# Graph transformer layer with neighbour averaging, linear attention and routed experts

A Trainium2 kernel in Tile, and a series of changes to it. Each change is traced through the code, then its result is given.

The kernel handles 625 node rows as five tiles of up to 128 and writes most operands as a high part plus a low part, so that `ts_half` forms each product from three matmuls accumulated in PSUM. Large weights come through `Stream`, which loads them on the sync queue and, outside the overflow loop, splits them on the scalar engine and the vector or GpSimd engine into `wts` tiles with three slots per tag. Large activations rotate through six `big` slots, scratch through five `tmp` slots, and every accumulator through the eight banks of tag `ps`. Rare cases run in conditional blocks: a recount of the adjacency, low-part corrections, and a loop over overflow expert blocks; two of these blocks end with `hold(accs)`, which adds zero products to the accumulators open around them. Ordering comes from the tracked reads and writes of each tile, with some instructions kept explicitly in program order.

## The inputs

The reference program's inputs, by name, type and shape:

~~~text
x: float32 [625, 1024]
src: int32 [20000]
dst: int32 [20000]
L0_gnn_W_self0: float32 [1024, 1024]
L0_gnn_W_neigh0: float32 [1024, 1024]
L0_gnn_b0: float32 [1024]
L0_gnn_W_self1: float32 [1024, 1024]
L0_gnn_W_neigh1: float32 [1024, 1024]
L0_gnn_b1: float32 [1024]
L0_mix_Wq: float32 [1024, 1024]
L0_mix_Wk: float32 [1024, 1024]
L0_mix_Wv: float32 [1024, 1024]
L0_mix_Wo: float32 [1024, 1024]
L0_mix_bo: float32 [1024]
L0_ffn_router_w: float32 [1024, 8]
L0_ffn_w1: float32 [8, 1024, 1024]
L0_ffn_w2: float32 [8, 1024, 1024]
L0_ffn_shared_gate_up: float32 [1024, 2048]
L0_ffn_shared_down: float32 [1024, 1024]
L0_ffn_shared_gate_w: float32 [1024, 1]
~~~

## The kernel

This version passes the check below. Parts that the changes do not touch are left out, as marked.

~~~python
from contextlib import ExitStack
import concourse.bass as bass
import concourse.tile as tile
from concourse import mybir
from concourse.bass import ds
from concourse._compat import with_exitstack
from concourse.masks import make_identity
F32 = mybir.dt.float32
F32R = mybir.dt.float32r
F16 = mybir.dt.float16
BF16 = mybir.dt.bfloat16
I32 = mybir.dt.int32
U32 = mybir.dt.uint32
AF = mybir.ActivationFunctionType
ALU = mybir.AluOpType
AX = mybir.AxisListType
N = 625
T = 128
NT = -(-N // T)
NP = N + 1
D = 1024
KT = D // 128
XP = NT * T
E = 20000
NG = 10
ET = 125
CH = E // (ET * NG)
EP = E // (2 * ET)
WIN = 128
SPAN = NP + WIN
BITS = 5
HW = 313
RING = 40
NE = 8
CAPS = (224, 224, 224, 160, 160, 160, 128, 128)
WIDE = 6
REG = sum(CAPS)
OVB = 8
ROWS = REG + OVB * 128
SPARE = NT * T - N
ALL = ROWS + -(-2 * SPARE // 32) * 32
TURNED = [(half, 2 * g + u) for g in range(2) for half in range(2) for u in range(2)]
RANKS = (0, 1, 2, 6, 3, 4, 5, 7)
WARM = 20
MORE = 3
PARTS = ((0, 314), (314, 312))
EPS = 1e-5
MAGIC = 1.5 * 2.0 ** 23
def rows(t):
    return slice(0, min(T, N - t * T))
def cols(t):
    return slice(t * T, min((t + 1) * T, N))
def pieces(t):
    n = min(T, N - t * T)
    m = n // 16 * 16
    return [(slice(t * T + a, t * T + b), slice(a, b)) for a, b in ((0, m), (m, n)) if b > a]
@with_exitstack
def gps_layer(ctx: ExitStack, tc: tile.TileContext, x, src, dst,
# ... lines 59 to 61 left out
    const = ctx.enter_context(tc.tile_pool(name="const", bufs=1))
    big = ctx.enter_context(tc.tile_pool(name="big", bufs=6))
    wts = ctx.enter_context(tc.tile_pool(name="wts", bufs=3))
    tmp = ctx.enter_context(tc.tile_pool(name="tmp", bufs=5))
    small = ctx.enter_context(tc.tile_pool(name="small", bufs=4))
    psum = ctx.enter_context(tc.tile_pool(name="psum", bufs=8, space=bass.MemoryType.PSUM))
    dram = ctx.enter_context(tc.tile_pool(name="dram", bufs=1, space=bass.MemoryType.DRAM))
    def slot_t(name, dt=F32R):
        t = big.tile([128, KT, XP], dt, name=name, tag="big")
        return t
    def slot_n(name, dt=F32):
        t = big.tile([128, NT, D], dt, name=name, tag="big")
        return t
    def bank(name="ps"):
        return psum.tile([128, 512], F32, name=name, tag="ps")
    def split(srcap, hi, lo, eng=None, order=lambda ins: ins):
        return (order(nc.scalar.copy(hi, srcap)), order((eng or nc.vector).tensor_sub(lo, srcap, hi.bitcast(F32))))
    class Stream:
        def __init__(self, ahead, pair=None):
            self.pair, self.one, self.ready = pair, None, []
            self.todo, self.loaded, self.ahead, self.raw = [], 0, ahead, {}
            self.used = 0
            self.stop, self.more = None, None
        def add(self, ap):
            self.todo.append(ap)
        def load(self, upto):
            while self.loaded < min(upto, len(self.todo), self.stop or upto):
                ap = self.todo[self.loaded]
                if callable(ap):
                    ap = self.todo[self.loaded] = ap()
                if self.one is not None:
                    r = self.one
                elif self.more is not None and self.loaded % 2:
                    r = self.more.tile([128, D], F32, name="wmore", tag="wmore", bufs=MORE)
                else:
                    r = wts.tile([128, D], F32, name="wraw", tag="wraw")
                v = r.rearrange("p (a b) -> p a b", b=ap.shape[2])
                dma = nc.sync.dma_start(v, ap)
                if self.loaded < 3:
                    tc.keep_in_program_order(dma)
                self.raw[self.loaded] = r
                self.loaded += 1
        def next(self, eng=None, **order):
            if self.ready:
                return self.ready.pop(0)
            i = self.used
            self.used += 1
            self.load(max(i + self.ahead, i + 1))
            ap = self.todo[i]
            r = self.raw.pop(i)
            if self.pair is not None:
                hi, lo = self.pair[:, i % 2, 0, :], self.pair[:, i % 2, 1, :]
            else:
                hi = wts.tile([128, D], F32R, name="whi", tag="whi")
                lo = wts.tile([128, D], F32R, name="wlo", tag="wlo")
            split(r, hi, lo, eng, **order)
            b = ap.shape[2]
            return (hi.rearrange("p (a b) -> p a b", b=b), lo.rearrange("p (a b) -> p a b", b=b))
    st = Stream(3)
    def cols_ap(w, o):
        return w.rearrange("(k p) n -> p k n", p=128)[:, :, o * 128:(o + 1) * 128]
    def rows_ap(w, half, u):
        return w.rearrange("(k p) n -> p k n", p=128)[:, 2 * u:2 * u + 2, half * 512:(half + 1) * 512]
    def row_aps(w):
        return [rows_ap(w, half, u) for half in range(2) for u in range(4)]
    def pair_aps(w):
        v = w.rearrange("(k p) n -> p k n", p=128)
        return [v[:, 4 * g:4 * g + 4, q * 256:(q + 1) * 256] for q in range(4) for g in range(2)]
    def add_ws(w, base=0):
        for o in range(KT):
            st.add(cols_ap(w, base + o))
    def add_ts(w):
        for ap in row_aps(w):
            st.add(ap)
    add_ws(wk)
    add_ws(ws0)
    add_ts(wq)
    add_ts(wv)
    add_ts(wn0)
    add_ts(wo)
    add_ts(wn1)
    add_ts(ws1)
    for o in range(KT):
        st.add(cols_ap(sgu, o))
        st.add(cols_ap(sgu, KT + o))
    def turned_aps(w):
        return [rows_ap(w, half, u) for half, u in TURNED]
    turns, turn_v = None, {}
    def ranked(w, aps, r, i):
        if r not in turn_v:
            turn_v[r] = nc.sync.value_load(turns[0:1, r:r + 1], min_val=0, max_val=NE - 1)
        return aps(w[ds(turn_v[r], 1)].rearrange("e k n -> (e k) n"))[i]
    for r in RANKS:
        for w, aps in ((w1, pair_aps), (w2, row_aps)) if r < WIDE else ((w1, row_aps), (w2, turned_aps)):
            for i in range(8):
                st.add(lambda w=w, aps=aps, r=r, i=i: ranked(w, aps, r, i))
    st.stop = len(st.todo)
    add_ts(sdown)
    def ts_half(xh, xl, accs, first=True, last=True, step=None):
        for u in range(4):
            wh, wl = st.next()
            for t in range(NT):
                c, acc = cols(t), accs[t][rows(t), :]
                for k in range(2):
                    kt = 2 * u + k
                    f = first and kt == 0
                    s = last and kt == KT - 1
                    nc.tensor.matmul(acc, xh[:, kt, c], wh[:, k, :], start=f, stop=False)
                    nc.tensor.matmul(acc, xh[:, kt, c], wl[:, k, :], start=False, stop=False)
                    nc.tensor.matmul(acc, xl[:, kt, c], wh[:, k, :], start=False, stop=s)
            if step:
                step(u)
    def hold(accs):
        for t in range(NT):
            nc.tensor.matmul(accs[t][rows(t), :128], zt[:, rows(t)], zt[:, :128], start=False, stop=False)
    def ws_tile(xh, xl, accs, parts, last=True, w=None, step=None):
        wh, wl = w or st.next()
        for kt in range(KT):
            for (c0, n), ps in zip(parts, accs):
                c = slice(c0, c0 + n)
                s = last and kt == KT - 1
                nc.tensor.matmul(ps[:, :n], wh[:, kt, :], xh[:, kt, c], start=kt == 0, stop=False)
                nc.tensor.matmul(ps[:, :n], wh[:, kt, :], xl[:, kt, c], start=False, stop=False)
                nc.tensor.matmul(ps[:, :n], wl[:, kt, :], xh[:, kt, c], start=False, stop=s)
            if step:
                step()
    at_ctx = ExitStack()
    atp = at_ctx.enter_context(tc.tile_pool(name="atp", bufs=1))
    edge_ctx = ExitStack()
    edgep = edge_ctx.enter_context(tc.tile_pool(name="edgep", bufs=1))
    warm = const.tile([1, 1], F32, name="warm")
    nc.vector.memset(warm, 1.0)
    nc.scalar.activation(warm, warm, AF.Sqrt)
    ident = const.tile([128, 128], F32, name="ident")
    make_identity(nc, ident)
    iota = edgep.tile([128, HW], F16, name="iota")
    nc.gpsimd.iota(iota, pattern=[[1, HW]], base=0, channel_multiplier=0,
                   allow_small_or_imprecise_dtypes=True)
    cold = edgep.tile([128, 512], BF16, name="cold")
# ... lines 201 to 204 left out
    mid = edgep.tile([128, 1], F32, name="mid")
    nc.gpsimd.memset(mid, MAGIC)
    def stats(xt, mv, half=None, order=None):
        st6 = half if half is not None else small.tile([128, 2, 6], F32, name="bnst")
# ... lines 209 to 211 left out
        (order or (lambda ins: ins))(nc.vector.bn_aggr(mv, st6[:mv.shape[0]]))
    def inv_std(var, y, z, a, order=lambda ins: ins):
        order(nc.vector.tensor_scalar(a, var, EPS, None, op0=ALU.add))
        order(nc.scalar.activation(y, a, AF.Sqrt))
# ... lines 216 to 226 left out
    def by_k(nat):
        return nat.rearrange("p (c k) -> p k c", k=KT)
# ... lines 229 to 239 left out
    def pad(*tiles):
        for t in tiles:
            nc.vector.memset(t[:, :, N:NP].bitcast(F32), 0.0)
# ... lines 243 to 249 left out
    ei = edgep.tile([EP, 2, 2 * ET], I32, name="ei")
    xts = big.tile([128, NT, D], F32, name="xts", tag="big")
    keep = tc.keep_in_program_order
    def load_x(t):
        for r, p in pieces(t):
            keep(nc.sync.dma_start(xts[p, t, :], x[r, :]))
# ... lines 256 to 262 left out
    lnv = const.tile([128, NT, 2], F32, name="lnv")
    nc.vector.memset(lnv, 1.0)
    lnt = const.tile([128, 3, NT], F32, name="lnt")
    def first_stats(t):
        stats(xts[rows(t), t, :], lnv[rows(t), t, :], order=keep)
    def first_scale(t):
        inv_std(lnv[:T, t:t + 1, 1], *(lnt[:T, i, t:t + 1] for i in range(3)), order=keep)
        keep(nc.vector.scalar_tensor_tensor(lnt[:T, 1, t:t + 1], lnv[:T, t:t + 1, 0], -1.0, lnt[:T, 0, t:t + 1],
                                            op0=ALU.mult, op1=ALU.mult))
    def first_norm(t):
        p = rows(t)
        keep(nc.scalar.activation(xts[p, t, :], xts[p, t, :], AF.Identity,
                                  bias=lnt[p, 1, t:t + 1], scale=lnt[p, 0, t:t + 1]))
    def first_turn(t):
        return to_t(xts[rows(t), t, :].rearrange("p (k c) -> p k c", c=128), t, xnh, xnl, keep, dict(order=keep))
    edges = edgep.tile([EP, 2, 2 * ET], F32, name="edges")
    edt = edgep.tile([128, 2, 2, NG, CH // 2], F32, name="edt")
    esrc, edst = edt[:ET, 0], edt[:ET, 1]
    first_dst = edgep.tile([128, NG], F32, name="first_dst")
    first_col = edgep.tile([1, NG], I32, name="first_col")
# ... lines 283 to 290 left out
    shared = big.tile([128, 8 * NP], F32, name="shared", tag="big")
    kbuf = shared[:, 5 * NP:].rearrange("p (i s) -> p i s", s=NP)
    ksum = const.tile([128, KT], F32, name="ksum")
    krs = const.tile([128, KT], F32, name="krs")
    kscr = const.tile([128, KT], F32, name="kscr")
# ... lines 296 to 303 left out
    def keys_exp(o):
        ke = kbuf[:, o % 3, :N]
        mx = small.tile([128, 2], F32, name="mx")
# ... lines 307 to 345 left out
    def keys_weights(o):
        wks[o] = st.next(nc.gpsimd, order=keep)
# ... lines 348 to 376 left out
    field = edgep.tile([128, 2, NG, CH // 2], F32, name="field")
    srow = edgep.tile([128, 2, NG, CH // 2], F32, name="srow")
    unit = edgep.tile([128, 2, NG, CH // 2], I32, name="unit")
# ... lines 380 to 388 left out
    hot = big.tile([128, RING, 2 * WIN], F16, name="hot", tag="big")
    packed = edgep.tile([128, SPAN], F32, name="packed")
# ... lines 391 to 421 left out
    b0n = const.tile([KT, 128], F32, name="b0n")
    nc.gpsimd.dma_start(b0n, b0.rearrange("(k p) -> k p", p=128))
    b0t = const.tile([128, KT], F32, name="b0t")
# ... lines 425 to 435 left out
    ath = atp.tile([128, NT, XP], F32R, name="ath")
    degs = const.tile([128, 5, NT], F32, name="degs")
    nc.gpsimd.memset(degs, 0.0)
    two = const.tile([128, 2], F32R, name="two")
    nc.vector.memset(two.bitcast(F32), 1.0)
    def unpack():
        for s in range(NT - 1, 0, -1):
            step = 2.0 ** (BITS * (s - 2))
            part = tmp.tile([128, NP], F32, name="part", tag="tmp")
# ... lines 445 to 450 left out
    def inverse_degrees():
        nc.vector.tensor_scalar(degs[:T, 1, :], degs[:T, 0, :], 1.0, None, op0=ALU.max)
        recip(degs[:T, 2, :], degs[:T, 1, :], degs[:T, 3, :])
# ... lines 454 to 463 left out
    rare = const.tile([1, 1], I32, name="rare")
    def look():
# ... lines 466 to 469 left out
        few = const.tile([1, 2], F32, name="few")
# ... lines 471 to 474 left out
    ard = dram.tile([NT * WIN, NP], F32, name="ard")
    atd = dram.tile([N, NP], F32R, name="atd")
    def recount():
        acc = tmp.tile([128, NP], F32, name="acc", tag="tmp")
        sep = tmp.tile([128, 2, HW], F32, name="sep", tag="tmp")
        ct = tmp.tile([128, HW], F32, name="ct", tag="tmp")
        nc.vector.tensor_tensor(edst, edst, first_dst[:ET, None, :, None].to_broadcast([ET, 2, NG, CH // 2]), op=ALU.add)
        nc.vector.tensor_scalar(field[:ET], esrc, float(HW), None, op0=ALU.is_ge)
        nc.vector.scalar_tensor_tensor(esrc, field[:ET], -float(HW), esrc, op0=ALU.mult, op1=ALU.add)
        nc.vector.tensor_scalar(field[:ET], field[:ET], 4095.0, 1.0, op0=ALU.mult, op1=ALU.add)
        with tc.For_i(0, NT, 1) as r:
            nc.vector.memset(acc, 0.0)
            with tc.For_i(0, NG, 1) as g:
                ps = bank("pa")
                for i in range(CH):
                    h = tmp.tile([128, WIN + HW + 1], F16, name="hrare", tag="tmp")
                    nc.vector.tensor_scalar(h[:ET, :WIN], iota[:ET, :WIN], edst[:, i // 8, ds(g, 1), i % 8], None, op0=ALU.is_equal)
                    nc.vector.tensor_scalar(h[:ET, WIN:WIN + HW], iota[:ET, :HW], esrc[:, i // 8, ds(g, 1), i % 8],
                                            field[:ET, i // 8, ds(g, 1), i % 8], op0=ALU.is_equal, op1=ALU.mult)
                    nc.tensor.matmul(ps[:, :HW], h[:ET, :WIN], h[:ET, WIN:WIN + HW], start=i == 0, stop=i == CH - 1)
                nc.scalar.activation(ct, ps[:, :HW], AF.Identity, bias=mid, scale=2.0 ** -12)
                nc.vector.tensor_scalar(sep[:, 1, :], ct, MAGIC, None, op0=ALU.subtract)
                nc.vector.scalar_tensor_tensor(sep[:, 0, :], sep[:, 1, :], -4096.0, ps[:, :HW],
                                               op0=ALU.mult, op1=ALU.add)
                nc.vector.tensor_add(acc, acc, sep.rearrange("p a s -> p (a s)"))
            nc.gpsimd.dma_start(ard[ds(r * WIN, WIN), :], acc)
            nc.vector.tensor_scalar(edst, edst, float(WIN), None, op0=ALU.subtract)
        for j in range(NT):
            aj = tmp.tile([128, NP], F32, name="aj", tag="tmp")
            nc.gpsimd.dma_start(aj[rows(j)], ard[cols(j), :])
            for s in range(NT):
                ps = bank("psat")
                nc.tensor.transpose(ps[rows(s), rows(j)], aj[rows(j), cols(s)], ident[rows(j), rows(j)])
                al = tmp.tile([128, T], F32R, name="al", tag="tmp")
                split(ps[rows(s), rows(j)], ath[rows(s), s, cols(j)], al[rows(s), rows(j)])
                nc.gpsimd.dma_start(atd[cols(s), cols(j)], al[rows(s), rows(j)])
        for t in range(NT):
            pt = bank("psdt")
            for s in range(NT):
                al = tmp.tile([128, T], F32R, name="al", tag="tmp")
                nc.gpsimd.dma_start(al[rows(s), rows(t)], atd[cols(s), cols(t)])
                nc.tensor.matmul(pt[rows(t), :2], ath[rows(s), s, cols(t)], two[rows(s)], start=s == 0, stop=False)
                nc.tensor.matmul(pt[rows(t), :2], al[rows(s), rows(t)], two[rows(s)], start=False, stop=s == NT - 1)
            nc.vector.tensor_copy(degs[rows(t), 0, t:t + 1], pt[rows(t), 0:1])
        inverse_degrees()
    def low_part(s):
        al = tmp.tile([128, NP], F32R, name="al", tag="tmp")
        nc.gpsimd.dma_start(al[rows(s), :N], atd[cols(s), :N])
        nc.vector.memset(al[rows(s), N:NP].bitcast(F32), 0.0)
        return al
    def inverse(t0, n):
        ps = bank("psd").rearrange("p (a b) -> p a b", b=128)
        for t in range(n):
            p = rows(t0 + t)
            nc.tensor.transpose(ps[:, t, p], degs[p, 2, t0 + t:t0 + t + 1].to_broadcast([p.stop, 128]), ident[p, p])
        c = slice(t0 * T, min((t0 + n) * T, N))
        nc.scalar.copy(dinv[:, c], ps.rearrange("p a b -> p (a b)")[:, :c.stop - c.start])
    xsd = dram.tile([ALL, D], F32, name="xsd")
    ysd = dram.tile([ALL, D], F32, name="ysd")
    zt = const.tile([128, 256], F32, name="zt")
    zrows = [(xsd, r) for r in range(0, ROWS, 256)] + [(ysd, r) for r in range(REG, ROWS, 256)]
    zrows = [(buf, r, min(256, ROWS - r)) for buf, r in zrows]
    def fill():
        for i, (buf, r, n) in enumerate(zrows):
            if i:
                nc.gpsimd.memset(zt, 0.0)
            else:
                nc.gpsimd.tensor_scalar(zt, hself[:, 7, :256], 0.0, 0.0, op0=ALU.max, op1=ALU.min)
            nc.gpsimd.dma_start(buf[r:r + n, :].rearrange("(p a) (c d) -> p (a c) d", p=128, d=256),
                                zt[:, None, :].to_broadcast([128, n // 32, 256]))
        nc.gpsimd.dma_start(ysd[ROWS:, :].rearrange("p (c d) -> p c d", d=256),
                            zt[:ALL - ROWS, None, :].to_broadcast([ALL - ROWS, 4, 256]))
    fill()
    qt = slot_t("qt", F32)
    def queries_back(half, t, q):
        qf, p = q.rearrange("p h d -> p (h d)"), rows(t)
        pt = bank("psqt").rearrange("p (a b) -> p a b", b=128)
        for k in range(4):
            nc.tensor.transpose(pt[:, k, p], qf[p, k * 128:(k + 1) * 128], ident[p, p])
        nc.scalar.copy(qt[:, 4 * half:4 * half + 4, cols(t)], pt[:, :, p])
    def queries(half, accs):
        for t in range(NT):
            p = rows(t)
            ps = accs[t][p, :].rearrange("p (h d) -> p h d", d=64)
            q = tmp.tile([128, 8, 64], F32, name="q", tag="tmp")
            qm = small.tile([128, 3, 8], F32, name="qm")
# ... lines 561 to 583 left out
    midp = mid_ctx.enter_context(tc.tile_pool(name="midp", bufs=1))
    dinv = midp.tile([128, NP], F32, name="dinv")
# ... lines 586 to 602 left out
    cbd = midp.tile([128, KT, 128], F32, name="cbd")
    nc.gpsimd.memset(cbd, 0.0)
    for o in range(KT):
        ps = bank("psc")
        for t in range(NT):
            c = slice(o * 128, (o + 1) * 128)
            nc.tensor.matmul(ps[:, :128], knat[rows(t), t, c], vnat[rows(t), t, c], start=t == 0, stop=t == NT - 1)
        for h in range(2):
            r = slice(h * 64, (h + 1) * 64)
            nc.vector.tensor_scalar(cbd[r, o, r], ps[r, r], krs[r, o:o + 1], None, op0=ALU.mult)
    def neighbours(xh, xl, gh, gl):
        for half in range(2):
            hs = slice(half * 512, (half + 1) * 512)
            accs = [bank("psg") for _ in range(NT)]
            ts_half(xh, xl, accs)
            for t in range(NT):
                split(accs[t][rows(t), :], gh[rows(t), t, hs], gl[rows(t), t, hs])
    g0h, g0l = slot_n("g0h", F32R), slot_n("g0l", F32R)
    neighbours(xnh, xnl, g0h, g0l)
    rare_v = nc.values_load(rare[0:1, 0:1], min_val=0, max_val=2)
    def low_parts():
        for s in range(NT):
            al = low_part(s)
            for o in range(KT):
                for c0, n in PARTS:
                    ps = bank("pslo")
                    c = slice(c0, min(c0 + n, N))
                    nc.tensor.matmul(ps[:, :n], g0h[rows(s), s, o * 128:(o + 1) * 128], al[rows(s), c0:c0 + n],
                                     start=True, stop=True)
                    lt = tmp.tile([128, NP], F32, name="lt", tag="tmp")
                    nc.vector.tensor_mul(lt[:, c], ps[:, :min(n, N - c0)], dinv[:, c])
                    nc.vector.tensor_add(hself[:, o, c], hself[:, o, c], lt[:, c])
    def low_step(half, u, accs):
        if (half, u) == (1, 1):
            with tc.If(rare_v > 0, preferred_fallthrough_block=False):
                recount()
                inverse(0, NT - 1)
                inverse(NT - 1, 1)
                low_parts()
                hold(accs)
    aoh, aol = slot_t("aoh"), slot_t("aol")
    for o in range(KT):
        for c0, n in PARTS:
            n = min(n, N - c0)
            ps = bank("psa")
            nc.tensor.matmul(ps[:, :n], cbd[:, o, :], qt[:, o, c0:c0 + n], start=True, stop=True)
            split(ps[:, :n], aoh[:, o, c0:c0 + n], aol[:, o, c0:c0 + n])
    bsums = big.tile([128, 2, D], F32, name="bsums", tag="big")
    bsum = bsums[:, 0, :]
    nc.gpsimd.dma_start(bsum[:T], b1[None, :].to_broadcast([T, D]))
    nc.gpsimd.dma_start(bsums[:T, 1, :], bo[None, :].to_broadcast([T, D]))
    nc.gpsimd.tensor_add(bsum[:T], bsum[:T], bsums[:T, 1, :])
    accd = dram.tile([N, D], F32, name="accd")
    for half in range(2):
        hs = slice(half * 512, (half + 1) * 512)
        accs = [bank("pso") for _ in range(NT)]
        ts_half(aoh, aol, accs, step=lambda u: low_step(half, u, accs))
        for t in range(NT):
            xr = tmp.tile([128, 512], F32, name="xr", tag="tmp")
            p = rows(t)
            for r, q in pieces(t):
                nc.gpsimd.dma_start(xr[q], x[r, hs])
            nc.gpsimd.tensor_add(xr[p], xr[p], bsum[p, hs])
            nc.vector.tensor_add(xr[p], accs[t][p, :], xr[p])
            for r, q in pieces(t):
                nc.gpsimd.dma_start(accd[r, hs], xr[q])
    hth, htl = slot_t("hth"), slot_t("htl")
    pad(hth, htl)
    def hidden_low(o, hr):
        nc.vector.scalar_tensor_tensor(htl[:, o, :N], hr[:, :N], 0.0, hth[:, o, :N].bitcast(F32),
                                       op0=ALU.max, op1=ALU.subtract)
    hrs = None
    for group in ((0, 1, 2), (3, 4, 5), (6, 7)):
        accs = {o: [bank("psag") for _ in PARTS] for o in group}
        def part(o, s, g, a, start=False, stop=False):
            for (c0, n), ps in zip(PARTS, accs[o]):
                nc.tensor.matmul(ps[:, :n], g[rows(s), s, o * 128:(o + 1) * 128], a[rows(s), s, c0:c0 + n],
# ... lines 680 to 682 left out
        for o in group:
# ... lines 684 to 687 left out
            hr = tmp.tile([128, NP], F32, name="hr", tag="tmp")
# ... lines 689 to 696 left out
    hidden_low(KT - 1, hrs)
    g1h, g1l = slot_n("g1h", F32R), slot_n("g1l", F32R)
    neighbours(hth, htl, g1h, g1l)
    x2 = slot_n("x2")
    def mean_low_step(half, u, accs):
        if (half, u) != (1, 1):
            return
        with tc.If(rare_v > 0, preferred_fallthrough_block=False):
            for s in range(NT):
                al = low_part(s)
                for t in range(NT):
                    for h in range(2):
                        hs = slice(h * 512, (h + 1) * 512)
                        ps = bank("pslo")
                        p = rows(t)
                        nc.tensor.matmul(ps[p, :], al[rows(s), cols(t)], g1h[rows(s), s, hs], start=True, stop=True)
                        nc.vector.scalar_tensor_tensor(x2[p, t, hs], ps[p, :], degs[p, 2, t:t + 1], x2[p, t, hs],
                                                       op0=ALU.mult, op1=ALU.add)
            hold(accs)
    for half in range(2):
        hs = slice(half * 512, (half + 1) * 512)
        accs = [bank("psx") for _ in range(NT)]
        for t in range(NT):
            for r, q in pieces(t):
                nc.gpsimd.dma_start(x2[q, t, hs], accd[r, hs])
        ts_half(hth, htl, accs, step=lambda u: mean_low_step(half, u, accs))
        for t in range(NT):
            p = rows(t)
            nc.vector.tensor_add(x2[p, t, hs], accs[t][p, :], x2[p, t, hs])
    xst = const.tile([128, NT, 2, 6], F32, name="xst")
    def turn(tiles):
        for t in tiles:
            to_t(by_k(xfn[rows(t), t, :]), t, xfh, xfl, tc.keep_in_program_order)
    def last_mean(group, before=(), after={}):
        accs = {t: [bank("psm") for _ in range(2)] for t in group}
        def mean(t, s, a, g, start=False, stop=False):
            for h in range(2):
                nc.tensor.matmul(accs[t][h][rows(t), :], a[rows(s), s, cols(t)], g[rows(s), s, h * 512:(h + 1) * 512],
# ... lines 735 to 737 left out
        for t in group:
# ... lines 739 to 744 left out
            for h in range(2):
                p = rows(t)
                xh = x2[p, t, h * 512:(h + 1) * 512]
                nc.vector.scalar_tensor_tensor(xh, accs[t][h][p, :], degs[p, 2, t:t + 1], xh,
                                               op0=ALU.mult, op1=ALU.add)
                nc.vector.bn_stats(xst[p, t, h, :], xh)
            last_norm(t)
            turn(after.get(t, ()))
    xfh, xfl, xfn = slot_t("xfh"), slot_t("xfl"), slot_n("xfn")
    nc.gpsimd.memset(xfn[96:, NT - 1, :], 0.0)
    pad(xfh, xfl)
    def last_norm(t):
        p = rows(t)
        stats(None, lnv[p, t, :], xst[:, t])
        y, z, a = (lnt[p, i, t:t + 1] for i in range(3))
        inv_std(lnv[p, t, 1:2], y, z, a)
        normalise(nc.scalar if t < NT - 1 else nc.vector, by_k(xfn[p, t, :]),
                  x2[p, t, :].rearrange("p (k c) -> p k c", k=KT), lnv[p, t, 0:1], y, z)
    last_mean((0, 1, 2))
# ... lines 764 to 767 left out
    late = ctx.enter_context(tc.tile_pool(name="late", bufs=1))
    rwf = late.tile([128, KT, 10], F32, name="rwf")
# ... lines 770 to 772 left out
    rwp = late.tile([128, KT, 2, 10], F32R, name="rwp")
    rwz = late.tile([128, KT, 2, 10], F32R, name="rwz")
# ... lines 775 to 777 left out
    lgt = late.tile([20, XP], F32, name="lgt")
# ... lines 779 to 787 left out
    SPARTS = ((0, 3 * T), (3 * T, NP - 3 * T))
    def shared_mul(o, g, u):
        for i, (c0, n) in enumerate(SPARTS):
            n = min(n, N - c0)
            sx = tmp.tile([128, 3 * T], F32, name="sgt", tag="tmp")
# ... lines 793 to 808 left out
    it8 = late.tile([128, NE], F32, name="it8")
    nc.gpsimd.iota(it8, pattern=[[1, NE]], base=0, channel_multiplier=0,
                   allow_small_or_imprecise_dtypes=True)
    onesb = late.tile([128, 128], BF16, name="onesb")
    nc.vector.memset(onesb, 1.0)
    before = late.tile([128, 128], BF16, name="before")
    jp = late.tile([128, 128], F32, name="jp")
# ... lines 816 to 818 left out
    def rt(name, *shape, dt=F32):
        return late.tile([128, *shape], dt, name=name)
# ... lines 821 to 823 left out
    def after_scatters(dma):
        for name in scatters:
            tc.add_manual_dep(dma.ins, name, mybir.DependencyInfo(
                mybir.DependencyClass.Sync, mybir.DependencyReason.DATA), reason="the rows of every token")
    def expert_load(row, n):
        xb = late.tile([128, 2 * D], F32, name="xb")
        if n == 128:
            after_scatters(nc.gpsimd.dma_start(xb[:, :D], xsd[ds(row, 128), :]))
        else:
            for q in range(4):
                after_scatters(nc.gpsimd.dma_start(
                    xb[q * 32:(q + 1) * 32, :8 * n].rearrange("r (t f) -> r t f", f=256),
                    xsd[ds(row, n), q * 256:(q + 1) * 256].rearrange("(t r) f -> r t f", r=32)))
        return xb
    def expert_in(xb, n):
        if n == 128:
            xs = big.tile([128, 2, KT, 128], F32R, name="xs", tag="big")
            for g in range(2):
                ps = bank("psxt").rearrange("p (a b) -> p a b", b=128)
                for k in range(4):
                    nc.tensor.transpose(ps[:, k, :], by_k(xb[:, :D])[:, 4 * g + k], ident)
                split(ps, xs[:, 0, 4 * g:4 * g + 4, :], xs[:, 1, 4 * g:4 * g + 4, :])
        else:
            xs = big.tile([128, KT, 2, n], F32R, name="xs", tag="big")
            for t0 in range(0, n // 32, 4):
                tb = min(4, n // 32 - t0)
                rows = xb[:, 256 * t0:256 * (t0 + tb)].rearrange("p (t c k) -> p t k c", k=KT, c=32)
                c = slice(32 * t0, 32 * (t0 + tb))
                for g in range(2):
                    k = slice(4 * g, 4 * g + 4)
                    raw = tmp.tile([128, 4, 32 * tb], F32, name="raw", tag="tmp")
                    tc.keep_in_program_order(nc.vector.transpose(
                        raw.rearrange("p k (t r) -> p t k r", r=32), rows[:, :, k]))
                    split(raw, xs[:, k, 0, c], xs[:, k, 1, c], nc.gpsimd)
        return xs
    def first(r):
        return sum(CAPS[:r])
# ... lines 861 to 863 left out
    for o in range(1, KT):
# ... lines 865 to 893 left out
        if o == 3:
# ... lines 895 to 930 left out
            nc.vector.tensor_sub(ovt[:T], ovt[:T], cap[:T])
            nc.vector.tensor_sub(ovt[:T], ovt[:T], base[:T])
            sm, sl = rt("sm", NT, NE), rt("sl", NT, NE)
            nc.vector.tensor_tensor(sm[:T], rk[:T, :NT, :], b8(cap[:T]), op=ALU.is_ge)
            nc.vector.tensor_tensor(sm[:T], sm[:T], b8(ovt[:T]), op=ALU.mult)
            nc.vector.tensor_add(sm[:T], sm[:T], rk[:T, :NT, :])
            nc.vector.tensor_tensor(sm[:T], sm[:T], b8(base[:T]), op=ALU.add)
            slot = [rt(f"slot{k}", NT, dt=I32) for k in range(2)]
            slf, token = rt("slf", NT), rt("token", 3, NT)
            nc.gpsimd.iota(token[:, 0, :], pattern=[[T, NT]], base=0, channel_multiplier=1,
                           allow_small_or_imprecise_dtypes=True)
            for k in range(2):
                nc.gpsimd.tensor_scalar(token[:, 1 + k, :], token[:, 0, :], float(N), None, op0=ALU.is_ge)
                nc.gpsimd.tensor_scalar(slf, token[:, 0, :], float(ROWS + k * SPARE - N), None, op0=ALU.add)
                nc.gpsimd.tensor_mul(token[:, 1 + k, :], token[:, 1 + k, :], slf)
            nc.gpsimd.tensor_scalar(token[:, 0, :], token[:, 0, :], float(N), None, op0=ALU.is_lt)
            for k in range(2):
                nc.vector.tensor_mul(sl[:T], sm[:T], oh[k][:T])
                nc.vector.reduce_sum(slf[:T], sl[:T], axis=AX.X)
                nc.vector.tensor_mul(slf, slf, token[:, 0, :])
                nc.vector.tensor_add(slot[k], slf, token[:, 1 + k, :])
            oe, oi = rt("oe", OVB), rt("oi", OVB + 1, dt=I32)
            for j in range(OVB):
                nc.vector.tensor_scalar(ovn[:1], ovb[:1, 1:], float(j), None, op0=ALU.is_le)
                nc.vector.reduce_sum(oe[:1, j:j + 1], ovn[:1], axis=AX.X)
            nc.vector.tensor_scalar(oi[:1, :OVB], oe[:1], float(NE - 1), None, op0=ALU.min)
            nc.vector.tensor_copy(oi[:1, OVB:], ovb[:1, NE:])
            nc.vector.tensor_tensor(above[:1], r8(rank[:1], 1), c8(it8[:1], 1), op=ALU.is_equal)
            nc.vector.tensor_tensor(above[:1], above[:1], r8(it8[:1], 1), op=ALU.mult)
            nc.vector.reduce_sum(key[:1], above[:1], axis=AX.X)
            nc.vector.tensor_copy(turns[:1], key[:1])
            for t in range(NT):
                for k in range(2):
                    sc = nc.gpsimd.indirect_dma_start(
                        out=xsd[:, :], out_offset=bass.IndirectOffsetOnAxis(ap=slot[k][:, t:t + 1], axis=0),
                        in_=xfn[:, t, :], in_offset=None)
                    tc.declare_no_dep(sc.ins, group="scatter", reason="every slot is written once")
                    tc.add_to_no_dep_group("scatter", sc.ins)
                    scatters.append(sc.ins.name)
# ... lines 970 to 973 left out
        if o == KT - 1:
            xs = expert_in(expert_load(first(RANKS[0]), CAPS[RANKS[0]]), CAPS[RANKS[0]])
        shared_mul(o, ga, up)
    st.more, st.ahead = late, 3 + MORE
    def expert_wide(row, n, xs, between):
        rest = n - 128
        beside = rest <= 64
        he = big.tile([128, KT, 384 if beside else 512], F32R, name="he", tag="big")
        main, more = 256, n if beside else 384
        for q in range(KT // 2):
            ps = [bank("pse") for _ in range(2)]
            for g in range(2):
                wh, wl = st.next()
                for a in range(2):
                    for k in range(4):
                        kt = 4 * g + k
                        c = slice(a * 128, (a + 1) * 128)
                        def low():
                            nc.tensor.matmul(ps[a][:, :n], wl[:, k, c], xs[:, kt, 0, :], start=False, stop=False)
                        if kt == KT - 1:
                            low()
                        nc.tensor.matmul(ps[a][:, :2 * n], wh[:, k, c], xs[:, kt], start=kt == 0, stop=kt == KT - 1)
                        if kt < KT - 1:
                            low()
            s = tmp.tile([128, 2, n], F32, name="set", tag="tmp")
            for a in range(2):
                nc.scalar.copy(s[:, a, :], ps[a][:, n:2 * n])
                nc.vector.tensor_add(s[:, a, :], ps[a][:, :n], s[:, a, :])
            nc.scalar.activation(s, s, AF.Silu)
            h2 = he[:, 2 * q:2 * q + 2]
            if beside:
                nc.scalar.copy(h2[:, :, :n], s)
                for a0, b0, m in ((0, main, 128), (128, more, rest)):
                    nc.vector.tensor_sub(h2[:, :, b0:b0 + m], s[:, :, a0:a0 + m], h2[:, :, a0:a0 + m].bitcast(F32))
            else:
                split(s, h2[:, :, :n], h2[:, :, 256:256 + n])
        r = between() if between else None
        for half in range(2):
            accs = [bank("psy") for _ in range(2)]
            for u in range(4):
                wh, wl = st.next()
                rows_product(accs[0], lambda kt, p: he[:, kt, p * main:p * main + 128], u, wh, wl)
                if beside:
                    for k in range(2):
                        kt = 2 * u + k
                        f, e = kt == 0, kt == KT - 1
                        both = (accs[1][:2 * rest], he[:, kt, 128:128 + 2 * rest], wh[:, k, :])
                        low = (accs[1][:rest], he[:, kt, 128:n], wl[:, k, :])
                        for m in (low, both) if e else (both, low):
                            nc.tensor.matmul(*m, start=f and m is both, stop=e and m is both)
                else:
                    rows_product(accs[1][:rest], lambda kt, p: he[:, kt, 128 + p * 256:n + p * 256], u, wh, wl)
            expert_out(row, accs[:1], half, nc.vector.tensor_copy)
            y = tmp.tile([128, 512], F32, name="y", tag="tmp")
            if beside:
                nc.scalar.copy(y[:rest], accs[1][rest:2 * rest])
                nc.vector.tensor_add(y[:rest], accs[1][:rest], y[:rest])
            else:
                nc.vector.tensor_copy(y[:rest], accs[1][:rest])
            nc.gpsimd.dma_start(ysd[ds(row + 128, rest), half * 512:(half + 1) * 512], y[:rest])
        return r
    def expert_out(row, accs, half, copy):
        for b, acc in enumerate(accs):
            y = tmp.tile([128, 512], F32, name="y", tag="tmp")
            copy(y, acc)
            nc.gpsimd.dma_start(ysd[ds(row + b * 128, 128), half * 512:(half + 1) * 512], y)
    def rows_product(acc, h, u, wh, wl):
        for k in range(2):
            kt = 2 * u + k
            nc.tensor.matmul(acc, h(kt, 0), wh[:, k, :], start=kt == 0, stop=False)
            nc.tensor.matmul(acc, h(kt, 0), wl[:, k, :], start=False, stop=False)
            nc.tensor.matmul(acc, h(kt, 1), wh[:, k, :], start=False, stop=kt == KT - 1)
    def expert_narrow(row, xs, nxt, between=None):
        he = big.tile([128, 2, KT, 128], F32R, name="he", tag="big")
        s = [None, None]
        def turn(g):
            ps = bank("psht").rearrange("p (a b) -> p a b", b=128)
            for k in range(4):
                nc.tensor.transpose(ps[:, k, :], s[g][:, k * 128:(k + 1) * 128], ident)
            split(ps, he[:, 0, 4 * g:4 * g + 4, :], he[:, 1, 4 * g:4 * g + 4, :])
        for half in range(2):
            acc = bank("pse")
            for u in range(4):
                wh, wl = nxt()
                rows_product(acc, lambda kt, p: xs[:, p, kt], u, wh, wl)
                if half and u == 0:
                    turn(0)
            s[half] = tmp.tile([128, 512], F32, name="set", tag="tmp")
            nc.scalar.activation(s[half], acc, AF.Silu)
        r = between() if between else None
        accs = [bank("psy") for _ in range(2)]
        for i, (half, u) in enumerate(TURNED):
            wh, wl = nxt()
            rows_product(accs[half], lambda kt, p: he[:, p, kt], u, wh, wl)
            if i == 0:
                turn(1)
        for half in range(2):
            expert_out(row, accs[half:half + 1], half, nc.scalar.copy)
        return r
    for i, r in enumerate(RANKS):
        between = None
        if i < NE - 1:
            n = CAPS[RANKS[i + 1]]
            xb = expert_load(first(RANKS[i + 1]), n)
            between = lambda: expert_in(xb, n)
        if r < WIDE:
            xs = expert_wide(first(r), CAPS[r], xs, between)
        else:
            xs = expert_narrow(first(r), xs, st.next, between)
    st.stop = None
    st.load(st.used + st.ahead)
    st.ready = [st.next(), st.next()]
    n_over = nc.values_load(oi[0:1, OVB:OVB + 1], min_val=0, max_val=OVB)
    with tc.If(n_over > 0, preferred_fallthrough_block=False):
        with tc.For_i(0, n_over, 1) as j:
            ej = nc.values_load(oi[0:1, ds(j, 1)], min_val=0, max_val=NE - 1)
            row = REG + j * 128
            ovw = big.tile([128, 2, 2, D], F32R, name="ovw", tag="big")
            ov = Stream(1, pair=ovw)
            for w, aps in ((w1, row_aps), (w2, turned_aps)):
                for a in aps(w[ds(ej, 1)].rearrange("e k n -> (e k) n")):
                    ov.add(a)
            xb = expert_load(row, 128)
            ov.one = xb[:, D:]
            expert_narrow(row, expert_in(xb, 128), ov.next)
    ys = [slot_n(f"ys{k}") for k in range(2)]
    for t in range(NT):
        for k in range(2):
            nc.gpsimd.indirect_dma_start(
                out=ys[k][:, t, :], out_offset=None, in_=ysd[:, :],
                in_offset=bass.IndirectOffsetOnAxis(ap=slot[k][:, t:t + 1], axis=0))
    for half in range(2):
        hs = slice(half * 512, (half + 1) * 512)
        accs = [bank("psz") for _ in range(NT)]
        ts_half(sth, stl, accs)
        for t in range(NT):
            r = rows(t)
            o = x2[r, t, hs]
            for k in range(2):
                nc.vector.scalar_tensor_tensor(o, ys[k][r, t, hs], top[r, t, k:k + 1], o, op0=ALU.mult, op1=ALU.add)
            nc.vector.scalar_tensor_tensor(o, accs[t][r, :], sg[r, t:t + 1], o, op0=ALU.mult, op1=ALU.add)
            for r, p in pieces(t):
                nc.sync.dma_start(out[r, hs], x2[p, t, hs])
_INS = ['x', 'src', 'dst', 'L0_gnn_W_self0', 'L0_gnn_W_neigh0', 'L0_gnn_b0', 'L0_gnn_W_self1',
# ... lines 1118 to 1120 left out
_OUTS = [((N, D), 'float32')]
def kernel(**inputs):
# ... lines 1123 to 1129 left out
    for name in _INS:
        a = _np.ascontiguousarray(inputs[name])
        arrays[f"in_{name}_dram"] = a
        args.append(nc.dram_tensor(f"in_{name}_dram", a.shape, _mybir.dt.from_np(a.dtype), kind="ExternalInput").ap())
    for i, (shape, dtype) in enumerate(_OUTS):
        dt = _mybir.dt.from_np(_np.dtype(dtype))
        args.append(nc.dram_tensor(f"out_{i}_dram", shape, dt, kind="ExternalOutput").ap())
# ... lines 1137 to 1142 left out
~~~

## The check

Each version is built for the chip and then run in the instruction-level simulator with its race detector on. The run must end, and the outputs must be finite and agree with the reference within bounds. A version can fail by a data race (a PSUM bank conflict among them), a semaphore race, a deadlock, NaN or inf, wrong values, a read of memory that it has not written, or a refusal by the build. The simulator fills memory that was never written with NaN and refuses most reads of bytes that still belong to an earlier tile. Tile gives a tile its slot at its first write; tiles of one tag take their slots in the order in which the code first writes them, while other ready work may be reordered; a deadlock over slots is found when the kernel is built.

## Change 1, to the kernel above

~~~diff
--- before.py
+++ after.py
@@ -712,7 +712,6 @@
                         nc.tensor.matmul(ps[p, :], al[rows(s), cols(t)], g1h[rows(s), s, hs], start=True, stop=True)
                         nc.vector.scalar_tensor_tensor(x2[p, t, hs], ps[p, :], degs[p, 2, t:t + 1], x2[p, t, hs],
                                                        op0=ALU.mult, op1=ALU.add)
-            hold(accs)
     for half in range(2):
         hs = slice(half * 512, (half + 1) * 512)
         accs = [bank("psx") for _ in range(NT)]
~~~

This removes the call `hold(accs)` that ends the conditional block in `mean_low_step`, so the block no longer touches the `psx` accumulators. Two things are to be checked: whether the `psx` groups open around the block stay whole and correctly ordered without those zero matmuls, and whether the block's updates of `x2` fall between the loads from `accd` and the later reads.

`ts_half` opens the five `psx` groups with `start=f` at `kt == 0` and ends them at `kt == KT - 1`. Each is a [128, 512] F32 tile, one 2 KiB bank. The block's `pslo` matmuls start their own groups, and the Trainium skill (PSUM — Partial Sum Buffer) states that such a start clears bits only in the bank written. `hold` added products of the zeroed `zt`, so the sums stay whole without it.

In half 1 the loads from `accd` precede the block, whose `scalar_tensor_tensor` updates `x2`. Then `nc.vector.tensor_add(x2[p, t, hs], accs[t][p, :], x2[p, t, hs])` reads `x2`, so it waits for the block. That add is also the only reader of `psx`, so it frees those banks.

The block starts as a unit, once as many `ps` slots are free as its body uses. The body writes 50 `pslo` tiles and names no `psx` tile, so it spreads over all 8 slots; 5 are held and 3 are free. The block waits for the banks, the banks for the add, and the add for the block.

Verdict: it deadlocks.

Result: the version deadlocked.

~~~text
DeadlockException: Deadlock detected!
Tile pslo_5257 (needed by I-5253, BassTileConditionalBlock from kernel.py::704) is waiting for a slot of tag 'ps' of pool 'psum' (bufs=8); only 5 of that tag's slots are held (by psx_5170, psx_5171, psx_5172, psx_5173, psx_5174), but this control-flow block can't start until as many are free as its body uses.
Tile whi_5999 (needed by I-6001, InstTensorCopy from kernel.py::78) is waiting for a slot of tag 'whi' (without tag= or offset=, a tile's tag is its name) of pool 'wts' (bufs=3); all of that tag's slots are held by whi_5744, whi_5750, whi_5943.
Tile wraw_6108 (needed by I-6109, InstDMACopy from kernel.py::99) is waiting for a slot of tag 'wraw' (without tag= or offset=, a tile's tag is its name) of pool 'wts' (bufs=3); all of that tag's slots are held by wraw_5748, wraw_5941, wraw_5997.
[cut]
~~~

## Change 2, to the kernel above

~~~diff
--- before.py
+++ after.py
@@ -1082,30 +1082,34 @@
             xs = expert_narrow(first(r), xs, st.next, between)
     st.stop = None
     st.load(st.used + st.ahead)
-    st.ready = [st.next(), st.next()]
     n_over = nc.values_load(oi[0:1, OVB:OVB + 1], min_val=0, max_val=OVB)
-    with tc.If(n_over > 0, preferred_fallthrough_block=False):
-        with tc.For_i(0, n_over, 1) as j:
-            ej = nc.values_load(oi[0:1, ds(j, 1)], min_val=0, max_val=NE - 1)
-            row = REG + j * 128
-            ovw = big.tile([128, 2, 2, D], F32R, name="ovw", tag="big")
-            ov = Stream(1, pair=ovw)
-            for w, aps in ((w1, row_aps), (w2, turned_aps)):
-                for a in aps(w[ds(ej, 1)].rearrange("e k n -> (e k) n")):
-                    ov.add(a)
-            xb = expert_load(row, 128)
-            ov.one = xb[:, D:]
-            expert_narrow(row, expert_in(xb, 128), ov.next)
-    ys = [slot_n(f"ys{k}") for k in range(2)]
-    for t in range(NT):
-        for k in range(2):
-            nc.gpsimd.indirect_dma_start(
-                out=ys[k][:, t, :], out_offset=None, in_=ysd[:, :],
-                in_offset=bass.IndirectOffsetOnAxis(ap=slot[k][:, t:t + 1], axis=0))
+    ys = []
+    def last_step(half, u, accs):
+        if (half, u) != (0, 0):
+            return
+        with tc.If(n_over > 0, preferred_fallthrough_block=False):
+            with tc.For_i(0, n_over, 1) as j:
+                ej = nc.values_load(oi[0:1, ds(j, 1)], min_val=0, max_val=NE - 1)
+                row = REG + j * 128
+                ovw = big.tile([128, 2, 2, D], F32R, name="ovw", tag="big")
+                ov = Stream(1, pair=ovw)
+                for w, aps in ((w1, row_aps), (w2, turned_aps)):
+                    for a in aps(w[ds(ej, 1)].rearrange("e k n -> (e k) n")):
+                        ov.add(a)
+                xb = expert_load(row, 128)
+                ov.one = xb[:, D:]
+                expert_narrow(row, expert_in(xb, 128), ov.next)
+            hold(accs)
+        ys.extend(slot_n(f"ys{k}") for k in range(2))
+        for t in range(NT):
+            for k in range(2):
+                nc.gpsimd.indirect_dma_start(
+                    out=ys[k][:, t, :], out_offset=None, in_=ysd[:, :],
+                    in_offset=bass.IndirectOffsetOnAxis(ap=slot[k][:, t:t + 1], axis=0))
     for half in range(2):
         hs = slice(half * 512, (half + 1) * 512)
         accs = [bank("psz") for _ in range(NT)]
-        ts_half(sth, stl, accs)
+        ts_half(sth, stl, accs, step=lambda u: last_step(half, u, accs))
         for t in range(NT):
             r = rows(t)
             o = x2[r, t, hs]
~~~

This moves the overflow-expert loop and the `ys` gathers into a step after the first weight tile of the last pass, ends the block with `hold(accs)`, and drops `st.ready`. Two things are to be checked: whether the banks that five open `psz` accumulators leave suffice for `psxt`, `pse`, `psht` and `psy`, and whether every gather into `ys` follows the loop's writes to `ysd`.

The step runs after weight tile `u == 0`, when all five `psz` tiles have been written: 5 of the 8 `ps` slots are held and 3 are free. One trip of the `tc.For_i` body draws two `psxt` tiles in `expert_in`, then two `pse`, two `psht` and two `psy` in `expert_narrow`, eight in all. `hold(accs)` stands in the `tc.If` but after the `tc.For_i`, so the loop itself names no `psz` tile.

The gathers follow the loop in the code and read `ysd`, which `expert_out` writes, so tracked read-after-write order places them after it. That place holds.

The loop block starts only when as many slots are free as its body uses, which is 8. The five `psz` slots come free after `nc.vector.scalar_tensor_tensor(o, accs[t][r, :], ...)`, which needs the matmuls of `u` = 1 to 3. Those write the same accumulators as `hold(accs)` and follow it. `hold(accs)` and the loop stand inside one conditional unit. The loop waits for `psz`, `psz` for the matmuls of `u` = 1 to 3, and those, which depend on `hold`, for the whole conditional unit with the loop in it, even if `n_over` is zero at run time.

Verdict: it deadlocks.

Result: the version deadlocked.

~~~text
DeadlockException: Deadlock detected!
Tile psxt_9989 (needed by I-9959, BassTileLoopBlock from kernel.py::1091) is waiting for a slot of tag 'ps' of pool 'psum' (bufs=8); only 5 of that tag's slots are held (by psz_9919, psz_9920, psz_9921, psz_9922, psz_9923), but this control-flow block can't start until as many are free as its body uses.
If the tiles on a line above must be live at the same time, raise bufs= for their tag or give some of them another tag.
  line 1141, in kernel: with _tile.TileContext(nc) as tc:
~~~

## Change 3, to the kernel above

~~~diff
--- before.py
+++ after.py
@@ -158,6 +158,7 @@
     st.stop = len(st.todo)
     add_ts(sdown)
     def ts_half(xh, xl, accs, first=True, last=True, step=None):
+        block = False
         for u in range(4):
             wh, wl = st.next()
             for t in range(NT):
@@ -166,14 +167,14 @@
                     kt = 2 * u + k
                     f = first and kt == 0
                     s = last and kt == KT - 1
-                    nc.tensor.matmul(acc, xh[:, kt, c], wh[:, k, :], start=f, stop=False)
+                    mm = nc.tensor.matmul(acc, xh[:, kt, c], wh[:, k, :], start=f, stop=False)
+                    if block:
+                        tc.keep_in_program_order(mm)
+                        block = False
                     nc.tensor.matmul(acc, xh[:, kt, c], wl[:, k, :], start=False, stop=False)
                     nc.tensor.matmul(acc, xl[:, kt, c], wh[:, k, :], start=False, stop=s)
             if step:
-                step(u)
-    def hold(accs):
-        for t in range(NT):
-            nc.tensor.matmul(accs[t][rows(t), :128], zt[:, rows(t)], zt[:, :128], start=False, stop=False)
+                block = step(u)
     def ws_tile(xh, xl, accs, parts, last=True, w=None, step=None):
         wh, wl = w or st.next()
         for kt in range(KT):
@@ -632,14 +633,14 @@
                     lt = tmp.tile([128, NP], F32, name="lt", tag="tmp")
                     nc.vector.tensor_mul(lt[:, c], ps[:, :min(n, N - c0)], dinv[:, c])
                     nc.vector.tensor_add(hself[:, o, c], hself[:, o, c], lt[:, c])
-    def low_step(half, u, accs):
+    def low_step(half, u):
         if (half, u) == (1, 1):
             with tc.If(rare_v > 0, preferred_fallthrough_block=False):
                 recount()
                 inverse(0, NT - 1)
                 inverse(NT - 1, 1)
                 low_parts()
-                hold(accs)
+            return True
     aoh, aol = slot_t("aoh"), slot_t("aol")
     for o in range(KT):
         for c0, n in PARTS:
@@ -656,7 +657,7 @@
     for half in range(2):
         hs = slice(half * 512, (half + 1) * 512)
         accs = [bank("pso") for _ in range(NT)]
-        ts_half(aoh, aol, accs, step=lambda u: low_step(half, u, accs))
+        ts_half(aoh, aol, accs, step=lambda u: low_step(half, u))
         for t in range(NT):
             xr = tmp.tile([128, 512], F32, name="xr", tag="tmp")
             p = rows(t)
@@ -698,7 +699,7 @@
     g1h, g1l = slot_n("g1h", F32R), slot_n("g1l", F32R)
     neighbours(hth, htl, g1h, g1l)
     x2 = slot_n("x2")
-    def mean_low_step(half, u, accs):
+    def mean_low_step(half, u):
         if (half, u) != (1, 1):
             return
         with tc.If(rare_v > 0, preferred_fallthrough_block=False):
@@ -712,14 +713,13 @@
                         nc.tensor.matmul(ps[p, :], al[rows(s), cols(t)], g1h[rows(s), s, hs], start=True, stop=True)
                         nc.vector.scalar_tensor_tensor(x2[p, t, hs], ps[p, :], degs[p, 2, t:t + 1], x2[p, t, hs],
                                                        op0=ALU.mult, op1=ALU.add)
-            hold(accs)
     for half in range(2):
         hs = slice(half * 512, (half + 1) * 512)
         accs = [bank("psx") for _ in range(NT)]
         for t in range(NT):
             for r, q in pieces(t):
                 nc.gpsimd.dma_start(x2[q, t, hs], accd[r, hs])
-        ts_half(hth, htl, accs, step=lambda u: mean_low_step(half, u, accs))
+        ts_half(hth, htl, accs, step=lambda u: mean_low_step(half, u))
         for t in range(NT):
             p = rows(t)
             nc.vector.tensor_add(x2[p, t, hs], accs[t][p, :], x2[p, t, hs])
~~~

This deletes `hold` and instead lets a step's return value make `ts_half` pass its next matmul to `tc.keep_in_program_order`. Two things are to be checked: whether marking that one matmul orders the block in `low_step` against the open `pso` groups, and whether the block in `mean_low_step` is ordered against the open `psx` groups by what that function returns.

At `(1, 1)` `low_step` returns `True`, so the first matmul of `u == 2` alone is marked. The block names no `pso` tile. Its `psat` (25), `psdt` (5) and `pslo` (80) tiles, with `pa` and `psd`, spread over all 8 `ps` slots, and it starts only when that many are free. `pso` holds 5.

Those five come free after `nc.vector.tensor_add(xr[p], accs[t][p, :], xr[p])`. Half 1's `xr` has tag `tmp`, as do the block's `acc`, `sep`, `ct`, `hrare`, `aj`, `al` and `lt`, which the code writes earlier. Tiles of one tag are first written in code order, so `xr` waits for the block. The block waits for `pso`, `pso` for the add, and the add for `xr`. If the mark also holds its matmul behind the block, the groups cannot even finish, so the mark opens no way out.

`mean_low_step` falls off its end after the `tc.If` and returns `None`, so nothing is marked there. Its block has a like circle through `x2` and `psx`, but `low_step` comes earlier in the program and stops first.

Verdict: it deadlocks.

Result: the version deadlocked.

~~~text
DeadlockException: Deadlock detected!
Tile pa_3587 (needed by I-3554, BassTileConditionalBlock from kernel.py::638) is waiting for a slot of tag 'ps' of pool 'psum' (bufs=8); only 5 of that tag's slots are held (by pso_3477, pso_3478, pso_3479, pso_3480, pso_3481), but this control-flow block can't start until as many are free as its body uses.
Tile whi_4801 (needed by I-4803, InstTensorCopy from kernel.py::78) is waiting for a slot of tag 'whi' (without tag= or offset=, a tile's tag is its name) of pool 'wts' (bufs=3); all of that tag's slots are held by whi_4693, whi_4729, whi_4765.
Tile wraw_4850 (needed by I-4851, InstDMACopy from kernel.py::99) is waiting for a slot of tag 'wraw' (without tag= or offset=, a tile's tag is its name) of pool 'wts' (bufs=3); all of that tag's slots are held by wraw_4727, wraw_4763, wraw_4799.
[cut]
~~~

## Change 4, to the kernel above

~~~diff
--- before.py
+++ after.py
@@ -698,31 +698,25 @@
     g1h, g1l = slot_n("g1h", F32R), slot_n("g1l", F32R)
     neighbours(hth, htl, g1h, g1l)
     x2 = slot_n("x2")
-    def mean_low_step(half, u, accs):
-        if (half, u) != (1, 1):
-            return
-        with tc.If(rare_v > 0, preferred_fallthrough_block=False):
-            for s in range(NT):
-                al = low_part(s)
-                for t in range(NT):
-                    for h in range(2):
-                        hs = slice(h * 512, (h + 1) * 512)
-                        ps = bank("pslo")
-                        p = rows(t)
-                        nc.tensor.matmul(ps[p, :], al[rows(s), cols(t)], g1h[rows(s), s, hs], start=True, stop=True)
-                        nc.vector.scalar_tensor_tensor(x2[p, t, hs], ps[p, :], degs[p, 2, t:t + 1], x2[p, t, hs],
-                                                       op0=ALU.mult, op1=ALU.add)
-            hold(accs)
     for half in range(2):
         hs = slice(half * 512, (half + 1) * 512)
         accs = [bank("psx") for _ in range(NT)]
-        for t in range(NT):
-            for r, q in pieces(t):
-                nc.gpsimd.dma_start(x2[q, t, hs], accd[r, hs])
-        ts_half(hth, htl, accs, step=lambda u: mean_low_step(half, u, accs))
+        ts_half(hth, htl, accs)
         for t in range(NT):
             p = rows(t)
+            nc.gpsimd.dma_start(x2[p, t, hs], accd[cols(t), hs])
             nc.vector.tensor_add(x2[p, t, hs], accs[t][p, :], x2[p, t, hs])
+    with tc.If(rare_v > 0, preferred_fallthrough_block=False):
+        for s in range(NT):
+            al = low_part(s)
+            for t in range(NT):
+                for half in range(2):
+                    hs = slice(half * 512, (half + 1) * 512)
+                    ps = bank("pslo")
+                    p = rows(t)
+                    nc.tensor.matmul(ps[p, :], al[rows(s), cols(t)], g1h[rows(s), s, hs], start=True, stop=True)
+                    nc.vector.scalar_tensor_tensor(x2[p, t, hs], ps[p, :], degs[p, 2, t:t + 1], x2[p, t, hs],
+                                                   op0=ALU.mult, op1=ALU.add)
     xst = const.tile([128, NT, 2, 6], F32, name="xst")
     def turn(tiles):
         for t in tiles:
~~~

This moves the conditional low-part update of `x2` from inside the second half's pass to after both halves, and loads `x2` from `accd` in one DMA per tile after each pass. Two things are to be checked: whether the block's updates of `x2` come after both halves' sums and before `last_mean` reads them, and whether each load covers all rows its `tensor_add` reads.

Both halves' `nc.vector.tensor_add(x2[p, t, hs], accs[t][p, :], x2[p, t, hs])` now stand before the `tc.If`. The block's `scalar_tensor_tensor` reads and writes the same `x2` ranges, and `last_mean` updates them later through `xh`. Tracked read-after-write order gives adds, block, `last_mean`. No `psx` tile is used after the block begins, so the adds free all five banks without waiting for it, and the 8 slots that its 50 `pslo` tiles rotate through can come free. The `psm` tiles have the same tag and come later in the code, so they cannot take a slot first.

Each load writes `x2[p, t, hs]` with `p = rows(t)` from `accd[cols(t), hs]`: 128 rows for tiles 0 to 3, and rows 512:625, or 113, for tile 4. The add reads exactly `rows(t)`. The earlier stores fill `accd` by `pieces(t)`, 0:128 or 0:112 and 112:113, which covers the same 625 rows, and the load waits for them as a reader of that DRAM tile. `x2` is still the next `big` tile after `g1l`, so the slot order is unchanged.

Verdict: it passes the check.

Result: the version passed the check.

## Change 5, on top of change 4

~~~diff
--- before.py
+++ after.py
@@ -137,8 +137,8 @@
     add_ws(ws0)
     add_ts(wq)
     add_ts(wv)
+    add_ts(wo)
     add_ts(wn0)
-    add_ts(wo)
     add_ts(wn1)
     add_ts(ws1)
     for o in range(KT):
@@ -171,9 +171,6 @@
                     nc.tensor.matmul(acc, xl[:, kt, c], wh[:, k, :], start=False, stop=s)
             if step:
                 step(u)
-    def hold(accs):
-        for t in range(NT):
-            nc.tensor.matmul(accs[t][rows(t), :128], zt[:, rows(t)], zt[:, :128], start=False, stop=False)
     def ws_tile(xh, xl, accs, parts, last=True, w=None, step=None):
         wh, wl = w or st.next()
         for kt in range(KT):
@@ -610,36 +607,11 @@
         for h in range(2):
             r = slice(h * 64, (h + 1) * 64)
             nc.vector.tensor_scalar(cbd[r, o, r], ps[r, r], krs[r, o:o + 1], None, op0=ALU.mult)
-    def neighbours(xh, xl, gh, gl):
-        for half in range(2):
-            hs = slice(half * 512, (half + 1) * 512)
-            accs = [bank("psg") for _ in range(NT)]
-            ts_half(xh, xl, accs)
-            for t in range(NT):
-                split(accs[t][rows(t), :], gh[rows(t), t, hs], gl[rows(t), t, hs])
-    g0h, g0l = slot_n("g0h", F32R), slot_n("g0l", F32R)
-    neighbours(xnh, xnl, g0h, g0l)
     rare_v = nc.values_load(rare[0:1, 0:1], min_val=0, max_val=2)
-    def low_parts():
-        for s in range(NT):
-            al = low_part(s)
-            for o in range(KT):
-                for c0, n in PARTS:
-                    ps = bank("pslo")
-                    c = slice(c0, min(c0 + n, N))
-                    nc.tensor.matmul(ps[:, :n], g0h[rows(s), s, o * 128:(o + 1) * 128], al[rows(s), c0:c0 + n],
-                                     start=True, stop=True)
-                    lt = tmp.tile([128, NP], F32, name="lt", tag="tmp")
-                    nc.vector.tensor_mul(lt[:, c], ps[:, :min(n, N - c0)], dinv[:, c])
-                    nc.vector.tensor_add(hself[:, o, c], hself[:, o, c], lt[:, c])
-    def low_step(half, u, accs):
-        if (half, u) == (1, 1):
-            with tc.If(rare_v > 0, preferred_fallthrough_block=False):
-                recount()
-                inverse(0, NT - 1)
-                inverse(NT - 1, 1)
-                low_parts()
-                hold(accs)
+    with tc.If(rare_v > 0, preferred_fallthrough_block=False):
+        recount()
+        inverse(0, NT - 1)
+        inverse(NT - 1, 1)
     aoh, aol = slot_t("aoh"), slot_t("aol")
     for o in range(KT):
         for c0, n in PARTS:
@@ -656,16 +628,35 @@
     for half in range(2):
         hs = slice(half * 512, (half + 1) * 512)
         accs = [bank("pso") for _ in range(NT)]
-        ts_half(aoh, aol, accs, step=lambda u: low_step(half, u, accs))
+        ts_half(aoh, aol, accs)
         for t in range(NT):
             xr = tmp.tile([128, 512], F32, name="xr", tag="tmp")
             p = rows(t)
-            for r, q in pieces(t):
-                nc.gpsimd.dma_start(xr[q], x[r, hs])
+            nc.gpsimd.dma_start(xr[p], x[cols(t), hs])
             nc.gpsimd.tensor_add(xr[p], xr[p], bsum[p, hs])
             nc.vector.tensor_add(xr[p], accs[t][p, :], xr[p])
-            for r, q in pieces(t):
-                nc.gpsimd.dma_start(accd[r, hs], xr[q])
+            nc.gpsimd.dma_start(accd[cols(t), hs], xr[p])
+    def neighbours(xh, xl, gh, gl):
+        for half in range(2):
+            hs = slice(half * 512, (half + 1) * 512)
+            accs = [bank("psg") for _ in range(NT)]
+            ts_half(xh, xl, accs)
+            for t in range(NT):
+                split(accs[t][rows(t), :], gh[rows(t), t, hs], gl[rows(t), t, hs])
+    g0h, g0l = slot_n("g0h", F32R), slot_n("g0l", F32R)
+    neighbours(xnh, xnl, g0h, g0l)
+    with tc.If(rare_v > 0, preferred_fallthrough_block=False):
+        for s in range(NT):
+            al = low_part(s)
+            for o in range(KT):
+                for c0, n in PARTS:
+                    ps = bank("pslo")
+                    c = slice(c0, min(c0 + n, N))
+                    nc.tensor.matmul(ps[:, :n], g0h[rows(s), s, o * 128:(o + 1) * 128], al[rows(s), c0:c0 + n],
+                                     start=True, stop=True)
+                    lt = tmp.tile([128, NP], F32, name="lt", tag="tmp")
+                    nc.vector.tensor_mul(lt[:, c], ps[:, :min(n, N - c0)], dinv[:, c])
+                    nc.vector.tensor_add(hself[:, o, c], hself[:, o, c], lt[:, c])
     hth, htl = slot_t("hth"), slot_t("htl")
     pad(hth, htl)
     def hidden_low(o, hr):
@@ -704,7 +695,8 @@
         ts_half(hth, htl, accs)
         for t in range(NT):
             p = rows(t)
-            nc.gpsimd.dma_start(x2[p, t, hs], accd[cols(t), hs])
+            for r, q in pieces(t):
+                nc.gpsimd.dma_start(x2[q, t, hs], accd[r, hs])
             nc.vector.tensor_add(x2[p, t, hs], accs[t][p, :], x2[p, t, hs])
     with tc.If(rare_v > 0, preferred_fallthrough_block=False):
         for s in range(NT):
@@ -972,8 +964,8 @@
     def expert_wide(row, n, xs, between):
         rest = n - 128
         beside = rest <= 64
-        he = big.tile([128, KT, 384 if beside else 512], F32R, name="he", tag="big")
-        main, more = 256, n if beside else 384
+        he = big.tile([128, KT, 2 * n], F32R, name="he", tag="big")
+        main, more = n + (rest if beside else 0), n + (0 if beside else 128)
         for q in range(KT // 2):
             ps = [bank("pse") for _ in range(2)]
             for g in range(2):
@@ -1000,7 +992,7 @@
                 for a0, b0, m in ((0, main, 128), (128, more, rest)):
                     nc.vector.tensor_sub(h2[:, :, b0:b0 + m], s[:, :, a0:a0 + m], h2[:, :, a0:a0 + m].bitcast(F32))
             else:
-                split(s, h2[:, :, :n], h2[:, :, 256:256 + n])
+                split(s, h2[:, :, :n], h2[:, :, n:])
         r = between() if between else None
         for half in range(2):
             accs = [bank("psy") for _ in range(2)]
@@ -1016,7 +1008,7 @@
                         for m in (low, both) if e else (both, low):
                             nc.tensor.matmul(*m, start=f and m is both, stop=e and m is both)
                 else:
-                    rows_product(accs[1][:rest], lambda kt, p: he[:, kt, 128 + p * 256:n + p * 256], u, wh, wl)
+                    rows_product(accs[1][:rest], lambda kt, p: he[:, kt, 128 + p * n:n + p * n], u, wh, wl)
             expert_out(row, accs[:1], half, nc.vector.tensor_copy)
             y = tmp.tile([128, 512], F32, name="y", tag="tmp")
             if beside:
@@ -1078,7 +1070,7 @@
     st.load(st.used + st.ahead)
     st.ready = [st.next(), st.next()]
     n_over = nc.values_load(oi[0:1, OVB:OVB + 1], min_val=0, max_val=OVB)
-    with tc.If(n_over > 0, preferred_fallthrough_block=False):
+    with tc.If(n_over > 0):
         with tc.For_i(0, n_over, 1) as j:
             ej = nc.values_load(oi[0:1, ds(j, 1)], min_val=0, max_val=NE - 1)
             row = REG + j * 128
~~~

This runs the `wo` pass before `neighbours`, splits the first conditional block in two, removes `hold`, and packs `he` into `2 * n` columns. Two things are to be checked: whether tiles are drawn from `st` in the order `add_ts` now queues them, and whether `main`, `more` and every `he` slice agree with where the low parts are written for each capacity.

Each `add_ts` queues eight tiles and each `ts_half` draws four, so a pass of two halves uses one matrix. The queue now runs `wo`, `wn0`, `wn1`, `ws1`, and the code draws for `aoh`, for `neighbours(xnh, xnl, g0h, g0l)`, for `neighbours(hth, htl, g1h, g1l)`, then for `x2`: the same order. `aoh` and `aol` are last read in the `wo` pass, before `g0h` and `g0l` are first written. No accumulator is open across either block: `psc` is read before the first, and `split` reads `psg` before the second, so their banks come free without the block.

For `n` = 160, `rest` is 32, `main` 192 and `more` 160. High parts fill 0:160, low parts 192:320 for the first 128 rows and 160:192 for the others. Reads are 0:128, 192:320, 128:192 in `both` and 128:160 in `low`.

For `n` = 224, `main` is 224; `split` fills 0:224 and 224:448. Reads are 0:128, 224:352, 128:224 and 352:448. Every slice meets its own rows inside the 320 or 448 columns.

Verdict: it passes the check.

Result: the version passed the check.
